# Attention output normalisation moved from VectorE to GpSimd, through a ScalarE copy out of PSUM

A Trainium2 kernel in raw Bass, reviewed for correctness before it was run.

## The reference

~~~python
import numpy as np
import jax
import jax.numpy as jnp
def _softmax(x, axis=-1):
    return jax.nn.softmax(x, axis=axis)
def _gelu(x):
    return jax.nn.gelu(x, approximate=True)
def _silu(x):
    return jax.nn.silu(x)
def _sigmoid(x):
    return jax.nn.sigmoid(x)
def _layernorm(x, axis=-1, eps=1e-05):
    m = jnp.mean(x, axis=axis, keepdims=True)
    v = jnp.var(x, axis=axis, keepdims=True)
    return (x - m) / jnp.sqrt(v + eps)
def _scatter_add(tgt, idx, src, axis=0):
    return tgt.at[idx].add(src)
def _segment_sum(src, seg, n):
    return jax.ops.segment_sum(src, seg, n)
kernel_name = 'mk_xattn_ffn_d1_seqx_r8_694b48'
def setup_inputs(seed: int=0):
    np.random.seed(seed)
    _w = jnp.asarray
    def _rec_inputs():
        import jax
        import jax.numpy as jnp
        _rk = jax.random.key(seed)
        x = -0.0002928 + 1 * jax.random.normal(jax.random.fold_in(_rk, 1), (8, 256, 128), jnp.float32)
        _lenS = 256 - jax.random.randint(jax.random.fold_in(_rk, 7), (8,), 0, max(1, 256 // 4) + 1, jnp.int32)
        _lenS2 = 512 - jax.random.randint(jax.random.fold_in(_rk, 8), (8,), 0, max(1, 512 // 4) + 1, jnp.int32)
        _ctx_2048P = jax.random.normal(jax.random.fold_in(_rk, 11), (8, 16, 256), jnp.float32)
        _ctx_2048c = jax.random.dirichlet(jax.random.fold_in(_rk, 511), 0.3 * jnp.ones((16,), jnp.float32), (8, 512))
        _ctx_2048t = jnp.einsum('bsk,bkd->bsd', _ctx_2048c, _ctx_2048P)
        _ctx_2048t = _ctx_2048t * jax.lax.rsqrt(jnp.mean(jnp.square(_ctx_2048t)) + 1e-12) * 0.953939
        ctx_2048 = -0.000514642 + 1.00011 * (_ctx_2048t + 0.3 * jax.random.normal(jax.random.fold_in(_rk, 611), (8, 512, 256), jnp.float32))
        return (x, ctx_2048)
    x, ctx_2048 = _rec_inputs()
    def _L0_xattn_setup():
        import jax, jax.numpy as jnp
        import numpy as np
        NUM_HEADS = 16
        key = jax.random.key(seed)
        ks = jax.random.split(key, 5)
        dim = 128
        B, N, N_c = (4, 128, 32)
        x = jax.random.normal(ks[0], (B, N, dim), dtype=jnp.float32)
        context = jax.random.normal(ks[1], (B, N_c, 2 * dim), dtype=jnp.float32)
        w_qkv = jax.random.normal(ks[2], (3 * dim, dim), dtype=jnp.float32) * 0.02
        w_proj = jax.random.normal(ks[3], (dim, dim), dtype=jnp.float32) * 0.02
        b_proj = jax.random.normal(ks[4], (dim,), dtype=jnp.float32) * 0.02
        return {'x': x, 'context': context, 'w_qkv': w_qkv, 'w_proj': w_proj, 'b_proj': b_proj}
    _L0_xattn_all = _L0_xattn_setup()
    _L0_xattn_in = {k: v for k, v in _L0_xattn_all.items() if k in ('w_qkv', 'w_proj', 'b_proj')}
    del _L0_xattn_all
    def _L0_ffn_setup():
        import jax, jax.numpy as jnp
        import numpy as np
        E, K = (8, 2)
        key = jax.random.key(seed)
        ks = jax.random.split(key, 5)
        B, S, H, I = (2, 128, 128, 512)
        scale_h = 1.0 / np.sqrt(H)
        scale_i = 1.0 / np.sqrt(I)
        return {'hidden_states': jax.random.normal(ks[0], (B, S, H), jnp.float32), 'conf_w': jax.random.normal(ks[1], (E, H), jnp.float32) * 0.1 * scale_h, 'conf_b': jnp.zeros((E,), jnp.float32), 'gate_w': jax.random.normal(ks[2], (E, I, H), jnp.float32) * scale_h, 'up_w': jax.random.normal(ks[3], (E, I, H), jnp.float32) * scale_h, 'down_w': jax.random.normal(ks[4], (E, H, I), jnp.float32) * scale_i, 'wealth': jnp.ones((E,), jnp.float32)}
    _L0_ffn_all = _L0_ffn_setup()
    _L0_ffn_in = {k: v for k, v in _L0_ffn_all.items() if k in ('conf_w', 'conf_b', 'gate_w', 'up_w', 'down_w', 'wealth')}
    del _L0_ffn_all
    return {'x': x, 'ctx_2048': ctx_2048, 'L0_xattn_w_qkv': _L0_xattn_in['w_qkv'], 'L0_xattn_w_proj': _L0_xattn_in['w_proj'], 'L0_xattn_b_proj': _L0_xattn_in['b_proj'], 'L0_ffn_conf_w': _L0_ffn_in['conf_w'], 'L0_ffn_conf_b': _L0_ffn_in['conf_b'], 'L0_ffn_gate_w': _L0_ffn_in['gate_w'], 'L0_ffn_up_w': _L0_ffn_in['up_w'], 'L0_ffn_down_w': _L0_ffn_in['down_w'], 'L0_ffn_wealth': _L0_ffn_in['wealth']}
def reference(x, ctx_2048, L0_xattn_w_qkv, L0_xattn_w_proj, L0_xattn_b_proj, L0_ffn_conf_w, L0_ffn_conf_b, L0_ffn_gate_w, L0_ffn_up_w, L0_ffn_down_w, L0_ffn_wealth):
    import jax
    import jax.numpy as jnp
    def _L0_xattn_ref(x, context, w_qkv, w_proj, b_proj):
        import jax, jax.numpy as jnp
        import numpy as np
        NUM_HEADS = 16
        B, N, C = x.shape
        H = NUM_HEADS
        D = C // H
        scale = D ** (-0.5)
        qkv = (x @ w_qkv.T).reshape(B, N, 3, H, D).transpose(2, 0, 3, 1, 4)
        q, k, v = (qkv[0], qkv[1], qkv[2])
        N_c = context.shape[1]
        kv = context.reshape(B, N_c, 2, H, D).transpose(2, 0, 3, 1, 4)
        extra_k, extra_v = (kv[0], kv[1])
        k = jnp.concatenate([extra_k, k], axis=2)
        v = jnp.concatenate([extra_v, v], axis=2)
        dtype = q.dtype
        attn = jnp.einsum('bhnd,bhmd->bhnm', q * scale, k).astype(jnp.float32)
        attn = jax.nn.softmax(attn, axis=-1).astype(dtype)
        out = jnp.einsum('bhnm,bhmd->bhnd', attn, v)
        out = out.transpose(0, 2, 1, 3).reshape(B, N, C)
        return out @ w_proj.T + b_proj
    def _L0_ffn_ref(hidden_states, conf_w, conf_b, gate_w, up_w, down_w, wealth):
        import jax, jax.numpy as jnp
        import numpy as np
        E, K = (8, 2)
        x = hidden_states
        confidences = jax.nn.sigmoid(jnp.einsum('bsh,eh->bse', x, conf_w) + conf_b)
        bids = confidences * wealth
        top_bids, selected_experts = jax.lax.top_k(bids, K)
        sorted_bids = -jnp.sort(-bids, axis=-1)
        payments = jnp.broadcast_to(sorted_bids[..., K:K + 1], top_bids.shape)
        routing_weights = jax.nn.softmax(top_bids, axis=-1)
        combine = jnp.sum(jax.nn.one_hot(selected_experts, E, dtype=x.dtype) * routing_weights[..., None], axis=2)
        def ffn(gw, uw, dw):
            g = jnp.einsum('bsh,ih->bsi', x, gw)
            u = jnp.einsum('bsh,ih->bsi', x, uw)
            return jnp.einsum('bsi,hi->bsh', jax.nn.silu(g) * u, dw)
        expert_out = jax.vmap(ffn)(gate_w, up_w, down_w)
        output = jnp.einsum('ebsh,bse->bsh', expert_out, combine)
        return output
    x = x + _L0_xattn_ref(_layernorm(x, axis=-1), ctx_2048, L0_xattn_w_qkv, L0_xattn_w_proj, L0_xattn_b_proj)
    x = x + _L0_ffn_ref(_layernorm(x, axis=-1), L0_ffn_conf_w, L0_ffn_conf_b, L0_ffn_gate_w, L0_ffn_up_w, L0_ffn_down_w, L0_ffn_wealth)
    return x
_drawn_inputs = setup_inputs
def setup_inputs(seed=0):
    import zlib
    import numpy as np
    out = dict(_drawn_inputs(seed))
    spreads = {'L0_ffn_conf_b': (0.0, 0.1), 'L0_ffn_wealth': (1.0, 0.2)}
    factors = {'L0_xattn_w_qkv': 5.619}
    for name, (base, spread) in spreads.items():
        noise = np.random.default_rng([zlib.crc32(name.encode()), seed]).standard_normal(out[name].shape)
        drawn = base * np.exp(spread * noise) if base else spread * noise
        out[name] = jnp.asarray(drawn.astype(out[name].dtype))
    for name, factor in factors.items():
        out[name] = (out[name] * factor).astype(out[name].dtype)
    return out
~~~

## The kernel before

This version passed the check below.

Parts that the change does not touch are left out, as marked.

~~~python
from contextlib import ExitStack
import numpy as np
import concourse.bass as bass
from concourse import mybir
F32 = mybir.dt.float32
F32R = mybir.dt.float32r
I32 = mybir.dt.int32
ALU = mybir.AluOpType
ACT = mybir.ActivationFunctionType
AX = mybir.AxisListType
P = 128
B, N, C = 8, 256, 128
NC_ = 512
HEADS, D = 16, 8
QT = N // P
CT = NC_ // P
KT = CT + QT
KEYS = KT * P
TILES = B * QT
G = 4
T = HEADS // G
QUADS = B * T
ROWS = 32
SCALE = float(D) ** -0.5
EPS = 1e-5
E, I = 8, 512
IC = I // P
BANK = 512
# ... lines 29 to 31 left out
def layernorm(vec, act, src, dst, stats, aggr, rstd, done):
# ... lines 33 to 43 left out
    def vector_norm(i, first=False):
        if first:
            vec.wait_ge(std_in, 1)
            vec.reciprocal(rstd[:, 1, :], rstd[:, 0, :]).then_inc(rstd_in, 1)
            vec.wait_ge(rstd_in, 1)
        vec.tensor_scalar(dst[:, i, :], src[:, i, :], aggr[:, i, 0:1], rstd[:, 1, i:i + 1],
                          ALU.subtract, ALU.mult).then_inc(norm_out, 1)
    return vector_stats, scalar_std, vector_norm
XUNITS = 2 * KT
MUNITS = G + G // 2
GROUPS = 6
OWN = NC_
RING = 3
PAIR = G // 2
TILE = P // 2
STEP = 4
MAX_ROW = 3
def attend(nc, m, d):
    with ExitStack() as ctx:
        sem = lambda name: ctx.enter_context(nc.semaphore(name))
        sb = lambda name, shape, dt=F32: ctx.enter_context(nc.sbuf_tensor(name, shape, dt))
        psum = lambda name, banks=1: ctx.enter_context(nc.psum_tensor(name, [P, banks * BANK], F32))
        x_in, w_in, bias_in, proj_in = [sem(f"x_in{i}") for i in range(2)], sem("w_in"), sem("bias_in"), sem("proj_in")
        keysT_in, values_in = [sem(f"keysT_in{i}") for i in range(2)], [sem(f"values_in{i}") for i in range(2)]
        ident_zero, ident_done, const_done = sem("ident_zero"), sem("ident_done"), sem("const_done")
        blocks_zero, rows_const, mask_ready = sem("blocks_zero"), sem("rows_const"), sem("mask_ready")
        values_const, maxes_const = sem("values_const"), sem("maxes_const")
        stats_in, aggr_in, std_in, rstd_in, norm_out = [sem(n) for n in ("ln1_stats", "ln1_aggr", "ln1_std", "ln1_rstd", "ln1_norm")]
        xt_filled, xt_copied = sem("xt_filled"), sem("xt_copied")
        kq_filled, kq_copied = sem("kq_filled"), sem("kq_copied")
        v_filled, v_copied = sem("v_filled"), sem("v_copied")
        ctx_split, own_split, own_first = sem("ctx_split"), sem("own_split"), sem("own_first")
        bias_added = sem("bias_added")
        rows_in, max_in = [sem(f"rows_in{t}") for t in range(T)], [sem(f"max_in{t}") for t in range(T)]
        values_ready = sem("values_ready")
        max_filled, max_done, rowmax_ready, split_max = sem("max_filled"), sem("max_done"), sem("rowmax_ready"), sem("split_max")
        maxT_filled, maxT_copied = sem("maxT_filled"), sem("maxT_copied")
        exp_filled, exp_done = sem("exp_filled"), sem("exp_done")
        pv_filled, pv_copied = sem("pv_filled"), sem("pv_copied")
        out_filled, rsum_ready, out_done = sem("out_filled"), sem("rsum_ready"), sem("out_done")
        attnT_filled, attnT_copied = sem("attnT_filled"), sem("attnT_copied")
        proj_filled, proj_done = sem("proj_filled"), sem("proj_done")
        stats, aggr = sb("ln1_stats_sb", [P, TILES, 6]), sb("ln1_aggr_sb", [P, TILES, 2])
        warm = sb("warm", [P, 2])
        rstd = sb("ln1_rstd_sb", [P, 2, TILES])
        xn, xnT = sb("xn", [P, TILES, C]), sb("xnT", [P, N])
        wqkv, wproj, bias = sb("wqkv", [P, 3 * C]), sb("wproj", [P, C]), sb("bias", [P, C])
        ident_r = sb("ident_r", [P, P], F32R)
        raw = sb("raw", [P, 2, NC_ + 2 * N])
        parts = sb("parts", [P, 2, 2, NC_ + 2 * N], F32R)
        keys = sb("keys", [P, T, KEYS], F32R)
        masked = sb("masked", [P, 2, 2, PAIR, N])
        head_hot, mask = sb("head_hot", [P, HEADS]), sb("mask", [P, PAIR])
        blocks = sb("blocks", [P, T, PAIR, N], F32R)
        ctx_v, own_v = sb("ctx_v_sb", [P, 2, CT, C]), sb("own_v", [P, 2, QT, C])
        value_cols = sb("value_cols", [P, T, KT, G, ROWS])
        max_part, rowmax = sb("max_part", [P, 2, 2, 2, PAIR, QT]), sb("rowmax", [P, 2, G, QT])
        maxes, maxT = sb("maxes", [P, 2, QT, P], F32R), sb("maxT", [2 * G, 2, N], F32R)
        probs = [sb(f"probs{i}", [P, KT, G, N]) for i in range(2)]
        pv_sb, rsum = sb("pv_sb", [P, N]), sb("rsum", [P, 2, QT, G, 1])
        attn, attnT = sb("attn", [P, QT, C]), sb("attnT", [P, QT, P])
        max_ps = [psum(f"max_ps{i}", 2) for i in range(2)]
        ring_ps = [psum(f"ring_ps{i}") for i in range(RING)]
        pv_ps = psum("pv_ps")
        parts_f, keys_f, blocks_f, maxT_f = [a[:].bitcast(F32) for a in (parts, keys, blocks, maxT)]
        FIRST = 2 * QT
        block = ctx.enter_context(nc.Block())
        def steps(step):
            for s in range(-2, QUADS + 2):
                step(s, *divmod(s, T))
        has_scores = lambda s: 0 <= s < QUADS
        turns = [("xT", 0), ("kq", 0), ("v", 0), ("xT", 1)]
        for s in range(-2, QUADS + 2):
            b, r = divmod(s, T)
            later = 0 <= b < B - 2
            turns += [("exp", s * XUNITS + u) for u in range(2) if has_scores(s)]
            turns += [("proj", b - 1)] if r == 1 and b >= 1 else [("kq", b + 2)] if r == 2 and b + 2 < B else []
            turns += [("exp", s * XUNITS + u) for u in range(2, 4) if has_scores(s)]
            turns += [("max", s + 1)] if has_scores(s + 1) else []
            turns += [("exp", s * XUNITS + u) for u in range(4, 8) if has_scores(s)]
            turns += [("out", s - 1)] if 1 <= s <= QUADS else []
            turns += [("exp", s * XUNITS + u) for u in range(8, XUNITS) if has_scores(s)]
            turns += [("attnT", b - 1)] if r == 0 and b >= 1 else [("xT", b + 2)] if r == 1 and later else \
                [("v", b + 2)] if r == 2 and b + 2 < B else []
        turn = {unit: n for n, unit in enumerate(turns)}
        taken = {"exp": (exp_done, 1), "max": (maxT_copied, 1), "out": (out_done, 1), "attnT": (attnT_copied, 1),
                 "proj": (proj_done, 1), "xT": (xt_copied, 1), "kq": (kq_copied, 2), "v": (v_copied, 1)}
        def bank(kind, index):
            return ring_ps[turn[kind, index] % RING]
        def free_bank(pe, kind, index):
            n = turn[kind, index]
            if n >= RING:
                before, count = turns[n - RING]
                sem, parts_each = taken[before]
                pe.wait_ge(sem, parts_each * (count + 1))
            return ring_ps[n % RING]
        def load_keysT(engine, c):
            engine.dma_start(raw[:, c % 2, 0:NC_], d["ctx_kT"][c]).then_inc(keysT_in[c % 2], 16)
        def spread_blocks(engine, q):
            c, t = divmod(q, T)
            for j, part in enumerate((0, 0, 1)):
                engine.dma_start(blocks_f[j::STEP, t], masked[ROWS * t:ROWS * (t + 1), c % 2, part])\
                      .then_inc(rows_in[t], 16)
        def mask_queries(engine, c, part):
            spread = [P, PAIR, N]
            return engine.tensor_tensor(masked[:, c % 2, part],
                                        parts_f[:, c % 2, part, KEYS:KEYS + N].unsqueeze(1).to_broadcast(spread),
                                        mask[:].unsqueeze(2).to_broadcast(spread), ALU.mult)
        rows_spread = lambda q: 16 * (6 + 7 * (q // T))
        @block.sync
        def _(sp):
            def load_values(c):
                sp.dma_start(ctx_v[:, c % 2], d["ctx_v"][c].rearrange("(t p) f -> p t f", p=P)).then_inc(values_in[c % 2], 16)
            def spread_rows(q):
                c, t = divmod(q, T)
                high, rest = parts_f[:, c % 2, 0], parts_f[:, c % 2, 1]
                head = slice(ROWS * t, ROWS * (t + 1))
                for j, part in enumerate((high, rest, high)):
                    sp.dma_start(keys_f[j::STEP, t, :], part[head, 0:KEYS]).then_inc(rows_in[t], 16)
                if q:
                    spread_blocks(sp, q)
                if c:
                    sp.dma_start(blocks_f[MAX_ROW::ROWS, t], blocks_f[MAX_ROW + STEP::ROWS, t])\
                      .then_inc(rows_in[t], 16)
            x_view = d["x"].rearrange("b (t p) c -> p (b t) c", p=P)
# ... lines 169 to 172 left out
            load_values(0)
            sp.dma_start(bias[:], d["b_proj"].rearrange("(a c) -> a c", a=1).to_broadcast([P, C])).then_inc(bias_in, 16)
            sp.dma_start(wproj[:], d["w_projT"]).then_inc(proj_in, 16)
            load_values(1)
# ... lines 177 to 184 left out
            def step(s, b, r):
                if r == 0 and 0 <= b < B - 2:
                    sp.wait_ge(ctx_split, 2 * b + 2)
                    load_keysT(sp, b + 2)
                if r == 1 and 0 <= b < B - 2:
                    sp.wait_ge(values_ready, 2 * T * (b + 1))
                    load_values(b + 2)
                if has_scores(s + 1):
                    sp.wait_ge(maxT_copied, s + 2)
                    q = (s + 1) % T
                    sp.dma_start(blocks_f[MAX_ROW::ROWS, q], maxT_f[:, (s + 1) % 2, :]).then_inc(max_in[q], 16)
                if 4 <= s < 4 + 2 * E:
                    e, (w, src) = (s - 4) % E, ((m.gate, "gateT"), (m.up, "upT"))[(s - 4) // E]
                    sp.dma_start(w[:, e, :], d[src][e]).then_inc(m.gate_up_in, 16)
                if has_scores(s) and s + T < QUADS:
                    c = (s + T) // T
                    sp.wait_ge(ctx_split, 2 * c + 2)
# ... lines 202 to 206 left out
        def _(pool):
# ... lines 208 to 223 left out
                    pool.wait_ge(own_split, 4 * c - 3 + part)
                    mask_queries(pool, c, part).then_inc(own_split, 1)
            def fill_values(q):
                c, t = divmod(q, T)
                cols = slice(G * D * t, G * D * (t + 1))
                if t == 0:
                    pool.wait_ge(values_in[c % 2], 16 * (c // 2 + 1))
                    pool.wait_ge(v_copied, c + 1)
                pool.tensor_copy(value_cols[:, t, 0:CT, :, 0:D], heads(ctx_v[:, c % 2, :, cols])).then_inc(values_ready, 1)
                pool.tensor_copy(value_cols[:, t, CT:KT, :, 0:D], heads(own_v[:, c % 2, :, cols])).then_inc(values_ready, 1)
            def add_bias(c):
                pool.wait_ge(norm_out, QT * (c + 1))
                tiles = m.x[:, QT * c:QT * (c + 1), :]
                pool.tensor_tensor(tiles, tiles, bias[:].unsqueeze(1).to_broadcast([P, QT, C]), ALU.add)\
                    .then_inc(bias_added, 1)
            pool.memset(m.eps[:], EPS).then_inc(const_done, 1)
            pool.memset(m.ident[:], 0.0).then_inc(ident_zero, 1)
            pool.wait_ge(ident_zero, 1)
            pool.affine_select(out=m.ident[:], in_=m.ident[:], compare_op=ALU.not_equal, fill=1.0, base=0,
                               pattern=[[-1, P]], channel_multiplier=1).then_inc(ident_done, 1)
            for t in range(T):
                pool.memset(blocks[:, t].bitcast(F32), 0.0).then_inc(blocks_zero, 1)
            split_context(0)
            pool.wait_ge(ident_done, 1)
            pool.tensor_copy(ident_r[:], m.ident[:]).then_inc(ident_done, 1)
            pool.memset(maxes[:].bitcast(F32), 0.0).then_inc(maxes_const, 1)
            pool.memset(m.ones[:], 1.0)
            pool.memset(value_cols[:, :, :, :, D:D + 1], 1.0).then_inc(values_const, 1)
            pool.memset(value_cols[:, :, :, :, D + 1:ROWS], 0.0).then_inc(values_const, 1)
            split_context(1)
            for q in range(3):
# ... lines 255 to 257 left out
            def step(s, b, r):
                if has_scores(s + 1):
                    par, q = (s + 1) % 2, s + 1
                    slots = maxes[:, par, :, 0:2 * G].rearrange("p q (a h g) -> p a h g q", a=2, h=2)
                    all_max = rowmax[:, par].rearrange("p (a g) q -> p a g q", a=2)
                    pool.wait_ge(rowmax_ready, q + 1)
                    if q == 0:
                        pool.wait_ge(maxes_const, 1)
                    if q >= 2:
                        pool.wait_ge(maxT_filled, q - 1)
                    pool.tensor_copy(slots[:, :, 0], all_max).then_inc(split_max, 1)
                    pool.wait_ge(split_max, 2 * q + 1)
                    pool.tensor_tensor(slots[:, :, 1], all_max, slots[:, :, 0], ALU.subtract).then_inc(split_max, 1)
                if 0 <= s and s + 3 < QUADS:
                    wait_for(pool, pv_filled, s)
                    fill_values(s + 3)
                if r == 3 and b == -1:
                    split_own(1)
                    add_bias(0)
                    add_bias(1)
                if 0 <= b < B - 2:
                    if r == 1:
                        add_bias(b + 2)
                    if r == 2:
                        split_context(b + 2)
                    if r == 3:
                        split_own(b + 2)
            steps(step)
        @block.scalar
        def _(act):
            def deviation(first, last, done):
                act.wait_ge(aggr_in, last)
                act.activation(rstd[:, 0, first:last], aggr[:, first:last, 1], ACT.Sqrt, bias=m.eps[:], scale=1.0)\
                   .then_inc(std_in, 1)
            def copy_xT(c):
                act.wait_ge(xt_filled, c + 1)
                wait_for(act, v_filled, c)
                act.activation(xnT[:], bank("xT", c)[:, 0:N], ACT.Copy).then_inc(xt_copied, 1)
            def copy_keys_queries(c):
                act.wait_ge(kq_filled, c + 1)
                if c == 2:
                    act.wait_ge(own_first, 2)
                if c > 2:
                    act.wait_ge(own_split, 4 * (c - 2))
                act.activation(raw[:, c % 2, OWN:OWN + N], bank("kq", c)[:, 0:N], ACT.Copy).then_inc(kq_copied, 1)
                act.activation(raw[:, c % 2, OWN + N:OWN + 2 * N], bank("kq", c)[:, N:2 * N], ACT.Copy, scale=SCALE)\
                   .then_inc(kq_copied, 1)
            def copy_values(c):
                act.wait_ge(v_filled, c + 1)
                if c >= 2:
                    act.wait_ge(values_ready, 2 * T * (c - 1))
                act.activation(own_v[:, c % 2], bank("v", c)[:, 0:QT * C].rearrange("p (q c) -> p q c", c=C), ACT.Copy)\
                   .then_inc(v_copied, 1)
            load_keysT(act, 0)
# ... lines 312 to 323 left out
            def step(s, b, r):
                par = s % 2
                for u in range(XUNITS):
                    if u == 4:
                        if r == 2 and b + 2 < B:
                            copy_keys_queries(b + 2)
                        if 1 <= s <= QUADS:
                            act.wait_ge(pv_filled, s)
                            wait_for(act, out_filled, s - 1)
                            act.activation(pv_sb[:], pv_ps[:, 0:N], ACT.Copy).then_inc(pv_copied, 1)
                        if has_scores(s + 1):
                            act.wait_ge(maxT_filled, s + 2)
                            if s + 1 >= 2:
                                act.wait_ge(max_in[(s - 1) % T], 16 * ((s - 1) // T + 1))
                            act.activation(maxT[:, (s + 1) % 2, :], bank("max", s + 1)[0:2 * G, 0:N].bitcast(F32R), ACT.Copy)\
                               .then_inc(maxT_copied, 1)
                    if has_scores(s):
                        if u == 0:
                            wait_for(act, pv_filled, s - 1)
                        k, a = divmod(u, 2)
                        act.wait_ge(exp_filled, s * XUNITS + u + 1)
                        act.activation(probs[par][:, k, PAIR * a:PAIR * (a + 1)],
                                       bank("exp", s * XUNITS + u)[:].rearrange("p (g n) -> p g n", n=N), ACT.Exp).then_inc(exp_done, 1)
                if r == 0 and b >= 1:
                    act.wait_ge(attnT_filled, b)
                    wait_for(act, proj_filled, b - 1)
                    act.activation(attnT[:], bank("attnT", b - 1)[:, 0:QT * P].rearrange("p (q n) -> p q n", n=P), ACT.Copy)\
                       .then_inc(attnT_copied, 1)
                if r == 1 and 0 <= b < B - 2:
                    copy_xT(b + 2)
                if r == 2 and b + 2 < B:
                    copy_values(b + 2)
            steps(step)
        @block.vector
        def _(vec):
            def statistics(first, last):
                for i in range(first, last):
                    vec.bn_stats(stats[:, i, :], m.x[:, i, :]).then_inc(stats_in, 1)
                for i in range(first, last):
                    vec.wait_ge(stats_in, i + 1)
                    vec.bn_aggr(aggr[:, i, :], stats[:, i, :]).then_inc(aggr_in, 1)
            def inverse(first, last, count):
                vec.wait_ge(std_in, count)
                vec.reciprocal(rstd[:, 1, first:last], rstd[:, 0, first:last]).then_inc(rstd_in, 1)
                vec.wait_ge(rstd_in, count)
            def normalize_x(c):
                for i in range(QT * c, QT * (c + 1)):
                    vec.tensor_scalar(xn[:, i, :], m.x[:, i, :], aggr[:, i, 0:1], rstd[:, 1, i:i + 1],
                                      ALU.subtract, ALU.mult).then_inc(norm_out, 1)
            def reduce_unit(q, w):
                par = q % 2
                vec.wait_ge(max_filled, q * MUNITS + w + 1)
                if w < G:
                    g, i = divmod(w, QT)
                    out, bank = max_part[:, par, 0, :, g, i], max_ps[w % 2][:].rearrange("p (a n) -> p a n", n=NC_)
                else:
                    out, bank = max_part[:, par, 1, :, w - G], max_ps[w % 2][:].rearrange("p (a q n) -> p a q n", a=2, n=N)
                vec.reduce_max(out, bank, axis=AX.X).then_inc(max_done, 1)
            def row_maxima(q):
                par = q % 2
                vec.wait_ge(max_done, q * MUNITS + MUNITS)
                wait_for(vec, split_max, 2 * (q - 1))
                merged = max_part[:, par].rearrange("p k a g q -> p k (a g) q")
                vec.tensor_tensor(rowmax[:, par], merged[:, 0], merged[:, 1], ALU.max)\
                   .then_inc(rowmax_ready, 1)
            def normalize(q):
                t, par = q % T, q % 2
                quad_out = bank("out", q)[:, 0:QT * P].rearrange("p (q g k) -> p q g k", q=QT, g=G)
                vec.wait_ge(out_filled, q + 1)
                vec.reciprocal(rsum[:, par], quad_out[:, :, :, D:D + 1]).then_inc(rsum_ready, 1)
                vec.wait_ge(rsum_ready, q + 1)
                if t == 0:
                    wait_for(vec, attnT_filled, q // T)
                vec.tensor_tensor(attn[:, :, G * D * t:G * D * (t + 1)].rearrange("p q (g k) -> p q g k", g=G),
                                  quad_out[:, :, :, 0:D], rsum[:, par].to_broadcast([P, QT, G, D]), ALU.mult)\
                   .then_inc(out_done, 1)
            vec.memset(keys[:].bitcast(F32), -1.0).then_inc(rows_const, 1)
            vec.wait_ge(x_in[0], 16)
            statistics(0, FIRST)
            inverse(0, FIRST, 1)
            normalize_x(0)
            normalize_x(1)
            vec.wait_ge(x_in[1], 16)
            vec.wait_ge(ident_done, 1)
            vec.tensor_reduce(head_hot[:], m.ident[:].rearrange("p (h d) -> p h d", d=D), axis=AX.X, op=ALU.add)\
               .then_inc(mask_ready, 1)
            vec.wait_ge(mask_ready, 1)
            vec.tensor_reduce(mask[:], head_hot[:].rearrange("p (t g) -> p g t", g=PAIR), axis=AX.X, op=ALU.add)\
               .then_inc(mask_ready, 1)
            statistics(FIRST, FIRST + 4)
            vec.wait_ge(mask_ready, 2)
# ... lines 415 to 422 left out
            statistics(FIRST + 4, TILES)
            inverse(FIRST, TILES, 2)
            def step(s, b, r):
                for w in range(MUNITS):
                    if has_scores(s + 2):
                        reduce_unit(s + 2, w)
                    if w == 1 and r == 1 and b >= 1:
                        vec.wait_ge(proj_filled, b)
                        vec.wait_ge(bias_added, b)
                        tiles = m.x[:, QT * (b - 1):QT * b, :]
                        vec.tensor_tensor(tiles, bank("proj", b - 1)[:, 0:QT * C].rearrange("p (q c) -> p q c", c=C), tiles,
                                          ALU.add)\
                           .then_inc(proj_done, 1)
                    if w == 1 and r == 0 and 0 <= b < B - 2:
                        normalize_x(b + 2)
                    if w == 3 and 1 <= s <= QUADS:
                        normalize(s - 1)
                if has_scores(s + 2):
                    row_maxima(s + 2)
            steps(step)
        @block.tensor
        def _(pe):
            def transpose_x(c):
                pe.wait_ge(norm_out, QT * (c + 1))
                ps = free_bank(pe, "xT", c)
                for q in range(QT):
                    mm = pe.transpose(ps[:, q * P:(q + 1) * P], xn[:, QT * c + q, :], m.ident[:])
                mm.then_inc(xt_filled, 1)
            def project_keys_queries(c):
                pe.wait_ge(xt_copied, c + 1)
                ps = free_bank(pe, "kq", c)
                pe.matmul(ps[:, 0:N], wqkv[:, C:2 * C], xnT[:], start=True, stop=True)
                pe.matmul(ps[:, N:2 * N], wqkv[:, 0:C], xnT[:], start=True, stop=True).then_inc(kq_filled, 1)
            def project_values(c):
                ps = free_bank(pe, "v", c)
                for q in range(QT):
                    mm = pe.matmul(ps[:, q * C:(q + 1) * C], xnT[:, q * P:(q + 1) * P], wqkv[:, 2 * C:3 * C],
                                   start=True, stop=True)
                mm.then_inc(v_filled, 1)
            def max_half(q, w, a):
                t, rows = q % T, slice(TILE * a, TILE * (a + 1))
                if w == 0 and a:
                    pe.wait_ge(rows_in[t], rows_spread(q))
                if a:
                    wait_for(pe, max_done, q * MUNITS + w - 1)
                if w < G:
                    g, i = divmod(w, QT)
                    mm = pe.matmul(max_ps[w % 2][:, a * BANK:(a + 1) * BANK], blocks[rows, t, g, i * P:(i + 1) * P],
                                   keys[rows, t, 0:NC_], start=True, stop=True)
                else:
                    for i in range(QT):
                        first = a * BANK + i * N
                        mm = pe.matmul(max_ps[w % 2][:, first:first + N], blocks[rows, t, w - G, i * P:(i + 1) * P],
# ... lines 476 to 478 left out
            def transpose_maxima(q):
                pe.wait_ge(split_max, 2 * q + 2)
                ps = free_bank(pe, "max", q)[:].bitcast(F32R)
                for i in range(QT):
                    mm = pe.transpose(ps[:, i * P:(i + 1) * P], maxes[:, q % 2, i, :], ident_r[:])
                mm.then_inc(maxT_filled, 1)
            def exp_unit(q, u):
                t, (k, a) = q % T, divmod(u, 2)
                rows = slice(TILE * a, TILE * (a + 1))
                if u == 0:
                    pe.wait_ge(max_in[t], 16 * (q // T + 1))
                ps = free_bank(pe, "exp", q * XUNITS + u)
                pe.matmul(ps[:], keys[rows, t, k * P:(k + 1) * P], blocks[rows, t], start=True, stop=True)\
                  .then_inc(exp_filled, 1)
            def pv_tile(q, k):
                t = q % T
                if k == 0:
                    pe.wait_ge(values_ready, 2 * q + 2)
                    wait_for(pe, pv_copied, q)
                pe.wait_ge(exp_done, q * XUNITS + 2 * (k + 1))
                for g in range(G):
                    mm = pe.matmul(pv_ps[ROWS * g:ROWS * (g + 1), 0:N], value_cols[:, t, k, g, :],
                                   probs[q % 2][:, k, g, :], start=(k == 0), stop=(k == KT - 1))
                if k == KT - 1:
                    mm.then_inc(pv_filled, 1)
            def transpose_out(q):
                pe.wait_ge(pv_copied, q + 1)
                ps = free_bank(pe, "out", q)
                for i in range(QT):
                    mm = pe.transpose(ps[:, i * P:(i + 1) * P], pv_sb[:, i * P:(i + 1) * P], m.ident[:])
                mm.then_inc(out_filled, 1)
            def transpose_attention(b):
                pe.wait_ge(out_done, T * (b + 1))
                ps = free_bank(pe, "attnT", b)
                for i in range(QT):
                    mm = pe.transpose(ps[:, i * P:(i + 1) * P], attn[:, i, :], m.ident[:])
                mm.then_inc(attnT_filled, 1)
            def project_out(b):
                pe.wait_ge(attnT_copied, b + 1)
                ps = free_bank(pe, "proj", b)
                for i in range(QT):
                    mm = pe.matmul(ps[:, i * C:(i + 1) * C], attnT[:, i, :], wproj[:], start=True, stop=True)
                mm.then_inc(proj_filled, 1)
            pe.wait_ge(ident_done, 1)
# ... lines 523 to 531 left out
            def step(s, b, r):
                for i in range(GROUPS):
                    if i == 1:
                        if r == 1 and b >= 1:
                            project_out(b - 1)
                        if r == 2 and b + 2 < B:
                            project_keys_queries(b + 2)
                    if i == 2 and has_scores(s + 1):
                        transpose_maxima(s + 1)
                    for a in range(2):
                        if has_scores(s + 2):
                            max_half(s + 2, i, 1 - a)
                        if has_scores(s):
                            exp_unit(s, 2 * i + a)
                    if i == 3 and 1 <= s <= QUADS:
                        transpose_out(s - 1)
                    if i == 5:
                        if r == 0 and b >= 1:
                            transpose_attention(b - 1)
                        if r == 1 and 0 <= b < B - 2:
                            transpose_x(b + 2)
                        if r == 2 and b + 2 < B:
                            project_values(b + 2)
                    if i == 1 and has_scores(s - 1):
                        for k in (4, 5):
                            pv_tile(s - 1, k)
                    if i in (3, 5) and has_scores(s):
                        for k in (i - 3, i - 2):
                            pv_tile(s, k)
            steps(step)
class Memory:
    def __init__(self, nc, ctx):
        sb = lambda name, shape, dt=F32: ctx.enter_context(nc.sbuf_tensor(name, shape, dt))
# ... lines 565 to 569 left out
        self.gate_up_in = ctx.enter_context(nc.semaphore("gate_up_in"))
# ... lines 571 to 575 left out
SLOTS = (2 * TILES * P + E * (P - 1)) // P
SLOTS_PAD = -(-SLOTS // 4) * 4
PICKS = 2 * TILES * P
VECTOR_SLOTS = 5 * TILES // 4
CHUNKS = 4
def experts(nc, m, d, out):
    with ExitStack() as ctx:
        sem = lambda name: ctx.enter_context(nc.semaphore(name))
        sb = lambda name, shape, dt=F32: ctx.enter_context(nc.sbuf_tensor(name, shape, dt))
        psum = lambda name: ctx.enter_context(nc.psum_tensor(name, [P, BANK], F32))
# ... lines 586 to 608 left out
        h_dram = nc.dram_tensor("h_rows", (TILES * P, C), F32, kind="Internal").ap()
        outs_dram = nc.dram_tensor("pick_outs", (PICKS + SLOTS_PAD * P, C), F32, kind="Internal").ap()
# ... lines 611 to 661 left out
        CONSTS = 8
# ... lines 663 to 673 left out
        def hot_slot(engine, k):
            return engine.tensor_scalar(slot_hot[:, k, :], slot_of[:], slot[:, k:k + 1], pick_id[:, k:k + 1],
                                        ALU.is_equal, ALU.mult)
        @block.sync
        def _(sp):
# ... lines 679 to 756 left out
        def _(act):
            _, scalar_std, _ = layernorm(None, act, m.x, h, stats, aggr, rstd, ln)
            scalar_std(m.eps[:])
            for k in range(4):
                act.wait_ge(ht_filled, k + 1)
                act.activation(hT[:, k * BANK:(k + 1) * BANK], t_ps[k % 2][:], ACT.Copy).then_inc(ht_copied, 1)
            act.wait_ge(logits_done, 1)
            act.activation(bids[:], z[:], ACT.Sigmoid).then_inc(conf_done, 1)
            act.wait_ge(gap_ready, 2)
            act.activation(weight[:], gap[:], ACT.Sigmoid).then_inc(weights_done, 1)
            def step(i, r):
# ... lines 768 to 772 left out
                if exists(i, r, -1):
                    act.wait_ge(actT_filled, j)
                    wait_for(act, y_filled, j - 2)
                    act.activation(hiddenT[:, (r - 1) % 2], at_ps[(r - 1) % 2][:].rearrange("p (c n) -> p c n", n=P),
                                   ACT.Copy).then_inc(actT_copied, 1)
            slots(act, step, SLOTS_PAD + 1)
            n = TILES // CHUNKS
# ... lines 780 to 785 left out
        def _(vec):
# ... lines 787 to 793 left out
            vec.wait_ge(logits_filled, 1)
            over_tiles = lambda ap: ap.unsqueeze(1).to_broadcast([P, TILES, E])
            vec.tensor_tensor(z[:], up_ps[1][:, 0:TILES * E].rearrange("p (t e) -> p t e", e=E),
                              over_tiles(conf_all[:, 0, :]), ALU.add).then_inc(logits_done, 1)
# ... lines 798 to 802 left out
            vec.wait_ge(conf_done, 1)
            then(vec.tensor_tensor(bids[:], bids[:], over_tiles(conf_all[:, 1, :]), ALU.mult))
            pairs = [P, TILES, E, E]
            this, other = bids[:].unsqueeze(3).to_broadcast(pairs), bids[:].unsqueeze(2).to_broadcast(pairs)
            vec.wait_ge(mask_ready, 2)
            vec.wait_ge(const_ready, CONSTS)
            vec.tensor_tensor(pair2[:], other, this, ALU.is_gt)
            then(vec.tensor_tensor(pair[:], other, this, ALU.is_equal))
            then(vec.tensor_tensor(pair[:], pair[:], earlier[:].unsqueeze(1).to_broadcast(pairs), ALU.mult))
            then(vec.tensor_tensor(pair[:], pair[:], pair2[:], ALU.add))
            then(vec.tensor_reduce(rank[:], pair[:], axis=AX.X, op=ALU.add))
# ... lines 814 to 817 left out
            for k in range(2):
                op = vec.tensor_tensor(picked[:, k], top[:, k], bids[:], ALU.mult)
            then(op)
            then(vec.tensor_reduce(best[:, :, :, 0], picked[:], axis=AX.X, op=ALU.add))
# ... lines 822 to 824 left out
            then(vec.tensor_copy(count[:], t_ps[0][:, TILES * E:(TILES + 1) * E]))
            then(vec.tensor_tensor(full[:], count[:].unsqueeze(2).to_broadcast([P, E, TILES]), tile_start[:], ALU.is_gt))
            then(vec.tensor_reduce(tiles_of[:], full[:], axis=AX.X, op=ALU.add))
            then(vec.tensor_tensor(before_e[:], earlier[:], tiles_of[:].unsqueeze(1).to_broadcast([P, E, E]), ALU.mult))
            then(vec.tensor_reduce(first[:], before_e[:], axis=AX.X, op=ALU.add))
            then(vec.scalar_tensor_tensor(place[:], over_tiles(first[:]), float(P),
                                          t_ps[0][:, 0:TILES * E].rearrange("p (t e) -> p t e", e=E),
                                          ALU.mult, ALU.add))
            for k in range(2):
                op = vec.tensor_tensor(picked[:, k], top[:, k], place[:], ALU.mult)
            then(op)
            then(vec.tensor_reduce(row_f[:], picked[:], axis=AX.X, op=ALU.add))
# ... lines 837 to 847 left out
            then(vec.tensor_tensor(end[:], first[:], tiles_of[:], ALU.add))
            then(vec.tensor_tensor(ended[:], slot_index[:], end[0:1].unsqueeze(1).to_broadcast([1, SLOTS_PAD, E]), ALU.is_ge))
            then(vec.tensor_reduce(slot_e[:], ended[:, :, 0:E - 1], axis=AX.X, op=ALU.add))
            vec.tensor_copy(table[:], slot_e[:]).then_inc(table_ready, 1)
# ... lines 852 to 856 left out
            then(vec.tensor_tensor(token[:], found[:], second[:], ALU.subtract))
            vec.tensor_scalar(source[:], token[:], -1.0, 0.0, ALU.add, ALU.max).then_inc(sources_ready, 1)
            def copy_xT(j, r):
                vec.wait_ge(xT_filled, j + 1)
# ... lines 861 to 879 left out
            for t in range(TILES):
# ... lines 881 to 884 left out
                for k in range(2):
                    if k:
                        vec.wait_ge(summed, 2 * t + 1)
                    vec.scalar_tensor_tensor(m.x[:, t, :], y_in[:, k, t, :], weight[:, k, t, :], m.x[:, t, :],
                                             ALU.mult, ALU.add).then_inc(summed, 1)
        @block.tensor
        def _(pe):
# ... lines 892 to 972 left out
def kernel(x, ctx_2048, L0_xattn_w_qkv, L0_xattn_w_proj, L0_xattn_b_proj, L0_ffn_conf_w, L0_ffn_conf_b,
# ... lines 974 to 985 left out
    d = {k: nc.dram_tensor(f"{k}_dram", a.shape, mybir.dt.from_np(a.dtype), kind="ExternalInput").ap() for k, a in arrays.items()}
    out = nc.dram_tensor("out_dram", (B, N, C), F32, kind="ExternalOutput").ap()
# ... lines 988 to 991 left out
~~~

## The change

The change takes the softmax division of each quad's attention output off VectorE, which already carries the max reductions. ScalarE now copies the transposed output bank into a new SBUF tile `out_sb`, which releases the PSUM ring slot as soon as the copy ends. GpSimd then raises the row sums to the power of minus one and multiplies them into `attn`. A new semaphore `out_copied` links the copy to the bank ring and to GpSimd, while `out_done` still announces a finished `attn` slice.

~~~diff
--- before.py
+++ after.py
@@ -79,9 +79,9 @@
         max_filled, max_done, rowmax_ready, split_max = sem("max_filled"), sem("max_done"), sem("rowmax_ready"), sem("split_max")
         maxT_filled, maxT_copied = sem("maxT_filled"), sem("maxT_copied")
         exp_filled, exp_done = sem("exp_filled"), sem("exp_done")
         pv_filled, pv_copied = sem("pv_filled"), sem("pv_copied")
-        out_filled, rsum_ready, out_done = sem("out_filled"), sem("rsum_ready"), sem("out_done")
+        out_filled, out_copied, rsum_ready, out_done = sem("out_filled"), sem("out_copied"), sem("rsum_ready"), sem("out_done")
         attnT_filled, attnT_copied = sem("attnT_filled"), sem("attnT_copied")
         proj_filled, proj_done = sem("proj_filled"), sem("proj_done")
         stats, aggr = sb("ln1_stats_sb", [P, TILES, 6]), sb("ln1_aggr_sb", [P, TILES, 2])
         warm = sb("warm", [P, 2])
@@ -99,9 +99,10 @@
         value_cols = sb("value_cols", [P, T, KT, G, ROWS])
         max_part, rowmax = sb("max_part", [P, 2, 2, 2, PAIR, QT]), sb("rowmax", [P, 2, G, QT])
         maxes, maxT = sb("maxes", [P, 2, QT, P], F32R), sb("maxT", [2 * G, 2, N], F32R)
         probs = [sb(f"probs{i}", [P, KT, G, N]) for i in range(2)]
-        pv_sb, rsum = sb("pv_sb", [P, N]), sb("rsum", [P, 2, QT, G, 1])
+        pv_sb, out_sb = sb("pv_sb", [P, N]), sb("out_sb", [P, QT, G, ROWS])
+        rsum, minus_one = sb("rsum", [P, QT, G, 1]), sb("minus_one", [P, 1])
         attn, attnT = sb("attn", [P, QT, C]), sb("attnT", [P, QT, P])
         max_ps = [psum(f"max_ps{i}", 2) for i in range(2)]
         ring_ps = [psum(f"ring_ps{i}") for i in range(RING)]
         pv_ps = psum("pv_ps")
@@ -125,9 +126,9 @@
             turns += [("exp", s * XUNITS + u) for u in range(8, XUNITS) if has_scores(s)]
             turns += [("attnT", b - 1)] if r == 0 and b >= 1 else [("xT", b + 2)] if r == 1 and later else \
                 [("v", b + 2)] if r == 2 and b + 2 < B else []
         turn = {unit: n for n, unit in enumerate(turns)}
-        taken = {"exp": (exp_done, 1), "max": (maxT_copied, 1), "out": (out_done, 1), "attnT": (attnT_copied, 1),
+        taken = {"exp": (exp_done, 1), "max": (maxT_copied, 1), "out": (out_copied, 1), "attnT": (attnT_copied, 1),
                  "proj": (proj_done, 1), "xT": (xt_copied, 1), "kq": (kq_copied, 2), "v": (v_copied, 1)}
         def bank(kind, index):
             return ring_ps[turn[kind, index] % RING]
         def free_bank(pe, kind, index):
@@ -235,8 +236,19 @@
                 pool.wait_ge(norm_out, QT * (c + 1))
                 tiles = m.x[:, QT * c:QT * (c + 1), :]
                 pool.tensor_tensor(tiles, tiles, bias[:].unsqueeze(1).to_broadcast([P, QT, C]), ALU.add)\
                     .then_inc(bias_added, 1)
+            def normalize(q):
+                t = q % T
+                pool.wait_ge(out_copied, q + 1)
+                if t == 0:
+                    wait_for(pool, attnT_filled, q // T)
+                pool.tensor_tensor(rsum[:], out_sb[:, :, :, D:D + 1], minus_one[:].unsqueeze(1).unsqueeze(1).to_broadcast([P, QT, G, 1]), ALU.pow).then_inc(rsum_ready, 1)
+                pool.wait_ge(rsum_ready, q + 1)
+                pool.tensor_tensor(attn[:, :, G * D * t:G * D * (t + 1)].rearrange("p q (g k) -> p q g k", g=G),
+                                   out_sb[:, :, :, 0:D], rsum[:].to_broadcast([P, QT, G, D]), ALU.mult)\
+                    .then_inc(out_done, 1)
+            pool.memset(minus_one[:], -1.0)
             pool.memset(m.eps[:], EPS).then_inc(const_done, 1)
             pool.memset(m.ident[:], 0.0).then_inc(ident_zero, 1)
             pool.wait_ge(ident_zero, 1)
             pool.affine_select(out=m.ident[:], in_=m.ident[:], compare_op=ALU.not_equal, fill=1.0, base=0,
@@ -270,8 +282,10 @@
                     pool.tensor_tensor(slots[:, :, 1], all_max, slots[:, :, 0], ALU.subtract).then_inc(split_max, 1)
                 if 0 <= s and s + 3 < QUADS:
                     wait_for(pool, pv_filled, s)
                     fill_values(s + 3)
+                if 1 <= s <= QUADS:
+                    normalize(s - 1)
                 if r == 3 and b == -1:
                     split_own(1)
                     add_bias(0)
                     add_bias(1)
@@ -343,8 +357,13 @@
                         k, a = divmod(u, 2)
                         act.wait_ge(exp_filled, s * XUNITS + u + 1)
                         act.activation(probs[par][:, k, PAIR * a:PAIR * (a + 1)],
                                        bank("exp", s * XUNITS + u)[:].rearrange("p (g n) -> p g n", n=N), ACT.Exp).then_inc(exp_done, 1)
+                    if u == 7 and 1 <= s <= QUADS:
+                        act.wait_ge(out_filled, s)
+                        wait_for(act, out_done, s - 1)
+                        act.activation(out_sb[:], bank("out", s - 1)[:, 0:QT * P].rearrange("p (q g k) -> p q g k", q=QT, g=G),
+                                       ACT.Copy).then_inc(out_copied, 1)
                 if r == 0 and b >= 1:
                     act.wait_ge(attnT_filled, b)
                     wait_for(act, proj_filled, b - 1)
                     act.activation(attnT[:], bank("attnT", b - 1)[:, 0:QT * P].rearrange("p (q n) -> p q n", n=P), ACT.Copy)\
@@ -385,19 +404,8 @@
                 wait_for(vec, split_max, 2 * (q - 1))
                 merged = max_part[:, par].rearrange("p k a g q -> p k (a g) q")
                 vec.tensor_tensor(rowmax[:, par], merged[:, 0], merged[:, 1], ALU.max)\
                    .then_inc(rowmax_ready, 1)
-            def normalize(q):
-                t, par = q % T, q % 2
-                quad_out = bank("out", q)[:, 0:QT * P].rearrange("p (q g k) -> p q g k", q=QT, g=G)
-                vec.wait_ge(out_filled, q + 1)
-                vec.reciprocal(rsum[:, par], quad_out[:, :, :, D:D + 1]).then_inc(rsum_ready, 1)
-                vec.wait_ge(rsum_ready, q + 1)
-                if t == 0:
-                    wait_for(vec, attnT_filled, q // T)
-                vec.tensor_tensor(attn[:, :, G * D * t:G * D * (t + 1)].rearrange("p q (g k) -> p q g k", g=G),
-                                  quad_out[:, :, :, 0:D], rsum[:, par].to_broadcast([P, QT, G, D]), ALU.mult)\
-                   .then_inc(out_done, 1)
             vec.memset(keys[:].bitcast(F32), -1.0).then_inc(rows_const, 1)
             vec.wait_ge(x_in[0], 16)
             statistics(0, FIRST)
             inverse(0, FIRST, 1)
@@ -434,10 +442,8 @@
                                           ALU.add)\
                            .then_inc(proj_done, 1)
                     if w == 1 and r == 0 and 0 <= b < B - 2:
                         normalize_x(b + 2)
-                    if w == 3 and 1 <= s <= QUADS:
-                        normalize(s - 1)
                 if has_scores(s + 2):
                     row_maxima(s + 2)
             steps(step)
         @block.tensor
~~~

## The check

The check is the build for the chip, then a run in the instruction-level simulator with its race detector on. The run must end, and the outputs must be finite and agree with the reference within bounds. The ways it can end:

A. it passes
B. a data race: two accesses to the same memory (SBUF, PSUM or DRAM) that nothing orders, a PSUM bank conflict among them
C. a semaphore race: a wait that different increments can meet, or an increment or clear that is not ordered with a wait and can change what the wait sees
D. deadlock or hang: instructions wait on each other for ever, whether the build finds the cycle, the simulator stops, or the run times out
E. NaN or inf turns up in an output or on the way
F. wrong values: finite, but they differ from the reference by more than the check allows
G. a read of memory that was never written or still holds another tile's data, or an access out of bounds
H. the build refuses the kernel: no space, an operand or instruction that the hardware rules do not allow, or a check of the builder such as low-precision accumulation
I. the chip stops the program with an error

## The review, before the run

**Operand and instruction rules (least trusted place).** The reciprocal becomes `pool.tensor_tensor(rsum[:], out_sb[:, :, :, D:D + 1], minus_one..., ALU.pow)`.
- No other visible Pool instruction uses `pow`, so its legality on this engine rests on the builder and the ISA check. The spelling as a two-tensor operation with a constant tile looks deliberate.
- The shapes agree. `minus_one` is `[P, 1]`, becomes `[P, 1, 1, 1]` and broadcasts to `[P, 2, 4, 1]`. The other two operands are also `[P, 2, 4, 1]`.
- The multiply has the same three free dimensions VectorE used. Pool already takes three-free-dimension operands in `fill_values` and in the max split.
- GpSimd has no PSUM access (the Trainium skill, PSUM page). Every operand of both new Pool operations is in SBUF, so this is respected.

**`minus_one`.** `pool.memset(minus_one[:], -1.0)` carries no increment. Two instructions later the same engine increments `ident_zero`, and Pool waits on it at once. The baseline passes with the same pattern on VectorE: `pair2` is written without an increment and read only after later operations that were waited for. A residual race chance remains if Pool completion is modelled differently.

**PSUM ring.**
- On PE, `transpose_out(s-1)` comes at `i == 3`, after exp units 6 and 7. On ACT the copy comes at `u == 7`, after exp 7. `turns` puts `("out", s-1)` between exp 7 and exp 8, so all three orders agree.
- The bank is next taken by exp 10, whose `free_bank` waits for `out_copied >= s` through the edited `taken` entry. ACT issues that increment before exp 8, so PE is not stuck.
- ACT reads after `out_filled >= s`, which the last transpose raises. No ring bank is shared in flight.

**`out_sb`.** ACT overwrites it in step s after `wait_for(act, out_done, s - 1)`, so the multiply of quad s-2 has ended. The `pow` read precedes that multiply through `rsum_ready`. Pool reads after `out_copied >= q + 1`.

**`rsum`, now single-buffered.** The `pow` of quad q follows `out_copied >= q+1`. ACT produced that only after `out_done >= q`, so the old multiply has finished reading. `rsum_ready` rises once per quad and is waited for at q+1.

**`attn`.** Pool waits for `attnT_filled >= q // T` when t is 0. PE waits for `out_done >= T * (b + 1)`. Both counts are unchanged.

**Deadlock.**
- At s = 4b, PE blocks at `i == 5` for `out_done >= 4b`. That needs `normalize(4b-1)` in Pool step 4b, which needs ACT's copy at `u == 7`, which needs PE's `i == 3`. This goes only backwards.
- Pool's earlier waits in that step are `rowmax_ready` from VectorE step 4b-1 and `pv_filled >= 4b` from PE's `i == 1`. Both are already met.
- `normalize(4b)` in step 4b+1 waits for the transpose PE issued in step 4b.
- The max split PE needs in step s stands at the top of Pool's step, before the new wait. `split_context`, `split_own` and `add_bias` follow `normalize`, but their consumers come a step or more later.
- At s = 32, ACT and Pool still run the copy and `normalize(31)`. That makes 32 increments of each semaphore, enough for the final wait of 32.

**Lost transitive order.** VectorE no longer raises `out_done`. Its other products in the step loop keep their own waits: `max_done`, `norm_out`, `proj_done` and `rowmax_ready`. VectorE's own waits on `max_done` and `split_max` still order `max_part` and `rowmax`.

**Semaphore races.** `out_copied` is raised by ACT only. `out_done` and `rsum_ready` are raised by Pool only.

**Uninitialised reads and numerics.** The four 32-row matmuls fill all 128 partitions of `pv_ps`. The value columns beyond `D` are zeroed, so the whole part of the bank that is copied is written before the copy. Row sums come from the ones column and are positive, so the power is a plain reciprocal.

**Space.** `out_sb` adds 1 KiB per partition. The visible attention tiles come to about 138 KiB and the visible shared weights and `x` to about 40 KiB, against about 208 KiB usable.

Chances: A 77%, B 5%, C 2%, D 3%, E 1%, F 2%, G 1%, H 8%, I 1%.

Forecast: A.

## The result

The version passed the check. It also gave the right result on a Trainium2 chip.

## An earlier try

An earlier version of this change was refused by the build:

~~~text
AssertionError: tensor_tensor on nc.gpsimd: divide with in0 dt.float32, in1 dt.float32 and out dt.float32 has no Pool-engine datapath: with a floating-point out the Pool engine runs only pow, or add, subtract and mult on floating-point inputs (neuron-cc: NCC_IBIR766 "the Pool engine only supports pow/add/subtract/mult for float TensorTensor", or NCC_IXCG966 / NCC_IXCG083 when in0 is a 32- or 64-bit integer); use nc.vector.tensor_tensor
  line 295, in _: steps(step)
  line 113, in steps: step(s, *divmod(s, T))
  line 283, in step: normalize(s - 1)
  line 244, in normalize: pool.tensor_tensor(attn[:, :, G * D * t:G * D * (t + 1)].rearrange("p q (g k) -> p q g k", g=G),
~~~

From that version to this one:

~~~diff
--- before.py
+++ after.py
@@ -74,19 +74,19 @@
         v_filled, v_copied = sem("v_filled"), sem("v_copied")
         ctx_split, own_split, own_first = sem("ctx_split"), sem("own_split"), sem("own_first")
         bias_added = sem("bias_added")
         rows_in, max_in = [sem(f"rows_in{t}") for t in range(T)], [sem(f"max_in{t}") for t in range(T)]
         values_ready = sem("values_ready")
         max_filled, max_done, rowmax_ready, split_max = sem("max_filled"), sem("max_done"), sem("rowmax_ready"), sem("split_max")
         maxT_filled, maxT_copied = sem("maxT_filled"), sem("maxT_copied")
         exp_filled, exp_done = sem("exp_filled"), sem("exp_done")
         pv_filled, pv_copied = sem("pv_filled"), sem("pv_copied")
-        out_filled, out_copied, out_done = sem("out_filled"), sem("out_copied"), sem("out_done")
+        out_filled, out_copied, rsum_ready, out_done = sem("out_filled"), sem("out_copied"), sem("rsum_ready"), sem("out_done")
         attnT_filled, attnT_copied = sem("attnT_filled"), sem("attnT_copied")
         proj_filled, proj_done = sem("proj_filled"), sem("proj_done")
         stats, aggr = sb("ln1_stats_sb", [P, TILES, 6]), sb("ln1_aggr_sb", [P, TILES, 2])
         warm = sb("warm", [P, 2])
         rstd = sb("ln1_rstd_sb", [P, 2, TILES])
         xn, xnT = sb("xn", [P, TILES, C]), sb("xnT", [P, N])
         wqkv, wproj, bias = sb("wqkv", [P, 3 * C]), sb("wproj", [P, C]), sb("bias", [P, C])
         ident_r = sb("ident_r", [P, P], F32R)
         raw = sb("raw", [P, 2, NC_ + 2 * N])
@@ -95,18 +95,19 @@
         masked = sb("masked", [P, 2, 2, PAIR, N])
         head_hot, mask = sb("head_hot", [P, HEADS]), sb("mask", [P, PAIR])
         blocks = sb("blocks", [P, T, PAIR, N], F32R)
         ctx_v, own_v = sb("ctx_v_sb", [P, 2, CT, C]), sb("own_v", [P, 2, QT, C])
         value_cols = sb("value_cols", [P, T, KT, G, ROWS])
         max_part, rowmax = sb("max_part", [P, 2, 2, 2, PAIR, QT]), sb("rowmax", [P, 2, G, QT])
         maxes, maxT = sb("maxes", [P, 2, QT, P], F32R), sb("maxT", [2 * G, 2, N], F32R)
         probs = [sb(f"probs{i}", [P, KT, G, N]) for i in range(2)]
         pv_sb, out_sb = sb("pv_sb", [P, N]), sb("out_sb", [P, QT, G, ROWS])
+        rsum, minus_one = sb("rsum", [P, QT, G, 1]), sb("minus_one", [P, 1])
         attn, attnT = sb("attn", [P, QT, C]), sb("attnT", [P, QT, P])
         max_ps = [psum(f"max_ps{i}", 2) for i in range(2)]
         ring_ps = [psum(f"ring_ps{i}") for i in range(RING)]
         pv_ps = psum("pv_ps")
         parts_f, keys_f, blocks_f, maxT_f = [a[:].bitcast(F32) for a in (parts, keys, blocks, maxT)]
         FIRST = 2 * QT
         block = ctx.enter_context(nc.Block())
         def steps(step):
             for s in range(-2, QUADS + 2):
@@ -235,21 +236,24 @@
                 pool.wait_ge(norm_out, QT * (c + 1))
                 tiles = m.x[:, QT * c:QT * (c + 1), :]
                 pool.tensor_tensor(tiles, tiles, bias[:].unsqueeze(1).to_broadcast([P, QT, C]), ALU.add)\
                     .then_inc(bias_added, 1)
             def normalize(q):
                 t = q % T
                 pool.wait_ge(out_copied, q + 1)
                 if t == 0:
                     wait_for(pool, attnT_filled, q // T)
+                pool.tensor_tensor(rsum[:], out_sb[:, :, :, D:D + 1], minus_one[:].unsqueeze(1).unsqueeze(1).to_broadcast([P, QT, G, 1]), ALU.pow).then_inc(rsum_ready, 1)
+                pool.wait_ge(rsum_ready, q + 1)
                 pool.tensor_tensor(attn[:, :, G * D * t:G * D * (t + 1)].rearrange("p q (g k) -> p q g k", g=G),
-                                   out_sb[:, :, :, 0:D], out_sb[:, :, :, D:D + 1].to_broadcast([P, QT, G, D]), ALU.divide)\
+                                   out_sb[:, :, :, 0:D], rsum[:].to_broadcast([P, QT, G, D]), ALU.mult)\
                     .then_inc(out_done, 1)
+            pool.memset(minus_one[:], -1.0)
             pool.memset(m.eps[:], EPS).then_inc(const_done, 1)
             pool.memset(m.ident[:], 0.0).then_inc(ident_zero, 1)
             pool.wait_ge(ident_zero, 1)
             pool.affine_select(out=m.ident[:], in_=m.ident[:], compare_op=ALU.not_equal, fill=1.0, base=0,
                                pattern=[[-1, P]], channel_multiplier=1).then_inc(ident_done, 1)
             for t in range(T):
                 pool.memset(blocks[:, t].bitcast(F32), 0.0).then_inc(blocks_zero, 1)
             split_context(0)
             pool.wait_ge(ident_done, 1)
~~~

## Which parts matter

Each of these was run through the same check:

- the change without its part at lines 389 to 439 (from `def normalize(q):`) of the kernel before: was refused by the build ("AssertionError: reciprocal free size mismatch: AP[0] has 4 elements per partition, AP[1] has 8 elements per partition /   line 461, in _: steps(step) /   line 114, in steps: step(s, *divmod(s, T))")

## Why

**Pool operations.** The earlier try put `ALU.divide` on `nc.gpsimd` and the build refused it. The message says that with a floating-point output the Pool engine "runs only pow, or add, subtract and mult on floating-point inputs". The new `normalize` uses exactly `ALU.pow` and `ALU.mult`, so this evidence decides the legality question. All its operands are in SBUF, because ScalarE first copies the bank to `out_sb`. A Pool read of the ring bank itself would break the PSUM rule; the Trainium skill's PSUM page says GpSimd cannot reach PSUM (not run).

**The PSUM ring.**
- In `turns`, `("out", s - 1)` stands after exp units 4 to 7 and before unit 8.
- PE calls `transpose_out(s - 1)` at `i == 3`, after exp units 6 and 7. ACT copies at `u == 7`, after exp unit 7. All three orders agree.
- Up to s = 31 the bank's next user is exp unit 10, three turns on. `free_bank` makes it wait for `out_copied >= s`, which ACT raises before exp unit 8.
- The copy could not stand in the `u == 4` block. PE's exp unit 7 takes the bank of exp unit 4, and `out_filled` comes only after unit 7. ACT would wait for `out_filled` before taking unit 4, and PE for unit 4's `exp_done` (not run).

**Place in Pool's step.** The max split comes first and `normalize(s - 1)` later.
- If `normalize` came first, Pool would wait for `out_copied >= s`, raised at ACT's `u == 7`.
- ACT would first wait at `u == 4` for `maxT_filled >= s + 2`.
- That needs PE's `transpose_maxima(s + 1)` at `i == 2`, which waits for `split_max` from the split Pool had not reached. That is a cycle (not run).

**`out_sb` and `rsum`, one buffer each.** ACT's copy of quad s-1 follows `wait_for(act, out_done, s - 1)`, so the multiply of quad s-2 has ended. Pool's `pow` for quad q follows `out_copied >= q + 1`, and so also follows the multiply of quad q-1. This is why `rsum` could lose its parity dimension. Without ACT's wait, nothing visible would hold the copy back for that multiply in steps 31 and 32, so the copy could overwrite sums and values that Pool still reads (not run). In earlier steps ACT's wait on `maxT_filled` also follows a max split that Pool issues after the multiply.

**The VectorE code had to go.** With it kept, the build refused: "AP[0] has 4 elements per partition, AP[1] has 8 elements per partition". With `rsum` now `[P, QT, G, 1]`, `rsum[:, par]` leaves G = 4 elements against QT x G = 8 row sums. That run shows the shape conflict, and nothing about the doubled increments of `out_done` and `rsum_ready` that would have followed.

**Last step.** The copy's `if u == 7` stands outside `if has_scores(s)`. At s = 32 there are no scores, yet quad 31 is still copied and normalised. That gives 32 increments of `out_done`, which `transpose_attention(7)` needs. Nested inside, it would leave Pool waiting for `out_copied >= 32` (not run).

**`minus_one`.** Its memset raises no semaphore. Pool then waits on `ident_zero`, raised two instructions later, long before the first `pow`. The race detector accepted this.

**Numerics.** The ones column makes each row sum a positive sum of exponentials, so the power of minus one is an ordinary reciprocal. The outputs agreed with the reference.

**Not settled.** No run isolates any single wait, so the necessity of each is argued from the code. Nothing shown gives the error of `pow` alone, or whether the change made the kernel faster.

## On a chip

The version also gave the right result on a Trainium2 chip, so little is open beyond timing that varies between runs. The Trainium skill's GPSIMD page says consecutive Pool instructions do not hold the eight cores to each other. Of `minus_one` and `rsum`, each core here reads only the partitions it wrote itself, and the code also waits on `rsum_ready` between the power and the multiply.

## The review in hindsight

The review was right. The deciding step was to set three orders side by side: `turns` with "out" between exp 7 and exp 8, PE's `i == 3`, and ACT's `u == 7`. It then counted that exp 10 reuses the bank behind `out_copied >= s`. It also saw that ACT's wait on `out_done` protects both `out_sb` and the single-buffered `rsum`.

It gave the least trust to `ALU.pow` on Pool. That was a fair place to look: the earlier try failed on this very rule with `divide`, and the tool message shown afterwards names `pow` as allowed.

One small gap: its list of Pool's earlier waits in step 4b leaves out `pool.wait_ge(maxT_filled, q - 1)`. With q = s + 1 that asks for s transposes, and PE made the last of them in step s - 2. The wait is met, so the conclusion stands.

## What to carry to other kernels

When work moves from VectorE to GpSimd, check each ALU operation against what Pool runs on floats. The build refused `divide` here and accepted `pow` with `mult`; PSUM operands must first be copied to SBUF by another engine. Then place the new waits in each engine's program order and compare them with the bank ring's turn order, including the last steps where other work has stopped. If a scratch tile loses its second buffer, find the wait that ends the old read, and remove every user of the old shape.
